# Normalize stage: double-buffered input chunks, in-place normalisation, and a reordered Vector engine program with the edge tables split in two

A Trainium2 kernel in raw Bass, reviewed for correctness before it was run.

## The reference

~~~python
import numpy as np
import jax
import jax.numpy as jnp
def _softmax(x, axis=-1):
    return jax.nn.softmax(x, axis=axis)
def _gelu(x):
    return jax.nn.gelu(x, approximate=True)
def _silu(x):
    return jax.nn.silu(x)
def _sigmoid(x):
    return jax.nn.sigmoid(x)
def _layernorm(x, axis=-1, eps=1e-05):
    m = jnp.mean(x, axis=axis, keepdims=True)
    v = jnp.var(x, axis=axis, keepdims=True)
    return (x - m) / jnp.sqrt(v + eps)
def _scatter_add(tgt, idx, src, axis=0):
    return tgt.at[idx].add(src)
def _segment_sum(src, seg, n):
    return jax.ops.segment_sum(src, seg, n)
kernel_name = 'mk_gps_d1_gnn_r8_9a852e'
def setup_inputs(seed: int=0):
    np.random.seed(seed)
    _w = jnp.asarray
    def _rec_inputs():
        import jax
        import jax.numpy as jnp
        _gk = jax.random.key(seed)
        x = -8.776e-05 + 1 * jax.random.normal(jax.random.fold_in(_gk, 1), (6250, 512), jnp.float32)
        src = jax.random.randint(jax.random.fold_in(_gk, 2), (100000,), 0, 6250, jnp.int32)
        dst = jnp.minimum((6250 * jax.random.uniform(jax.random.fold_in(_gk, 3), (100000,)) ** 2.0).astype(jnp.int32), 49999)
        _o = jnp.argsort(dst, stable=True)
        src = src[_o]
        dst = dst[_o]
        return (x, src, dst)
    x, src, dst = _rec_inputs()
    def _L0_gnn_setup():
        import jax, jax.numpy as jnp
        import numpy as np
        N_NODES = 1250
        N_EDGES = 20000
        IN_DIM = 512
        OUT_DIM = 512
        LN_EPS = 1e-05
        key = jax.random.key(seed)
        k_x, k_src, k_ws, k_wn = jax.random.split(key, 4)
        x = jax.random.normal(k_x, (N_NODES, IN_DIM), dtype=jnp.float32)
        edge_src = jax.random.randint(k_src, (N_EDGES,), 0, N_NODES, dtype=jnp.int32)
        edge_dst = jnp.repeat(jnp.arange(N_NODES, dtype=jnp.int32), N_EDGES // N_NODES)
        deg = jnp.full((N_NODES,), float(N_EDGES // N_NODES), dtype=jnp.float32)
        scale = 1.0 / np.sqrt(IN_DIM)
        W_self = jax.random.normal(k_ws, (OUT_DIM, IN_DIM), dtype=jnp.float32) * scale
        W_neigh = jax.random.normal(k_wn, (OUT_DIM, IN_DIM), dtype=jnp.float32) * scale
        bias = jnp.zeros((OUT_DIM,), dtype=jnp.float32)
        gamma = jnp.ones((OUT_DIM,), dtype=jnp.float32)
        beta = jnp.zeros((OUT_DIM,), dtype=jnp.float32)
        return {'x': x, 'edge_src': edge_src, 'edge_dst': edge_dst, 'deg': deg, 'W_self': W_self, 'W_neigh': W_neigh, 'bias': bias, 'gamma': gamma, 'beta': beta}
    _L0_gnn_all = _L0_gnn_setup()
    _L0_gnn_in = {k: v for k, v in _L0_gnn_all.items() if k in ('W_self', 'W_neigh', 'bias', 'gamma', 'beta')}
    del _L0_gnn_all
    def _L0_mix_setup():
        import jax, jax.numpy as jnp
        import numpy as np
        HEADS = 8
        DIM_HEAD = 64
        EPS = 1e-05
        def layer_norm(x, gamma):
            mu = jnp.mean(x, axis=-1, keepdims=True)
            var = jnp.var(x, axis=-1, keepdims=True)
            return (x - mu) * jax.lax.rsqrt(var + EPS) * gamma
        key = jax.random.key(seed)
        k1, k2, k3 = jax.random.split(key, 3)
        b, n, dim = (4, 2048, 512)
        hidden = HEADS * DIM_HEAD
        x = jax.random.normal(k1, (b, n, dim), dtype=jnp.float32)
        norm_gamma = jnp.ones((dim,), dtype=jnp.float32)
        w_qkv = jax.random.normal(k2, (hidden * 3, dim), dtype=jnp.float32) * dim ** (-0.5)
        w_out = jax.random.normal(k3, (dim, hidden), dtype=jnp.float32) * hidden ** (-0.5)
        out_gamma = jnp.ones((dim,), dtype=jnp.float32)
        return {'x': x, 'norm_gamma': norm_gamma, 'w_qkv': w_qkv, 'w_out': w_out, 'out_gamma': out_gamma}
    _L0_mix_all = _L0_mix_setup()
    _L0_mix_in = {k: v for k, v in _L0_mix_all.items() if k in ('norm_gamma', 'w_qkv', 'w_out', 'out_gamma')}
    del _L0_mix_all
    def _L0_ffn_setup():
        import jax, jax.numpy as jnp
        import numpy as np
        B, S, D, H, E = (4, 1024, 512, 256, 8)
        key = jax.random.key(seed)
        ks = jax.random.split(key, 7)
        scale = 1.0 / np.sqrt(D)
        return {'x': jax.random.normal(ks[0], (B, S, D), dtype=jnp.float32), 'Wg': jax.random.normal(ks[1], (D, E), dtype=jnp.float32) * scale, 'bg': jnp.zeros((E,), dtype=jnp.float32), 'W1': jax.random.normal(ks[2], (E, D, H), dtype=jnp.float32) * scale, 'b1': jnp.zeros((E, H), dtype=jnp.float32), 'W2': jax.random.normal(ks[3], (E, H, D), dtype=jnp.float32) * (1.0 / np.sqrt(H)), 'b2': jnp.zeros((E, D), dtype=jnp.float32)}
    _L0_ffn_all = _L0_ffn_setup()
    _L0_ffn_in = {k: v for k, v in _L0_ffn_all.items() if k in ('Wg', 'bg', 'W1', 'b1', 'W2', 'b2')}
    del _L0_ffn_all
    return {'x': x, 'src': src, 'dst': dst, 'L0_gnn_W_self': _L0_gnn_in['W_self'], 'L0_gnn_W_neigh': _L0_gnn_in['W_neigh'], 'L0_gnn_bias': _L0_gnn_in['bias'], 'L0_gnn_gamma': _L0_gnn_in['gamma'], 'L0_gnn_beta': _L0_gnn_in['beta'], 'L0_mix_norm_gamma': _L0_mix_in['norm_gamma'], 'L0_mix_w_qkv': _L0_mix_in['w_qkv'], 'L0_mix_w_out': _L0_mix_in['w_out'], 'L0_mix_out_gamma': _L0_mix_in['out_gamma'], 'L0_ffn_Wg': _L0_ffn_in['Wg'], 'L0_ffn_bg': _L0_ffn_in['bg'], 'L0_ffn_W1': _L0_ffn_in['W1'], 'L0_ffn_b1': _L0_ffn_in['b1'], 'L0_ffn_W2': _L0_ffn_in['W2'], 'L0_ffn_b2': _L0_ffn_in['b2']}
def reference(x, src, dst, L0_gnn_W_self, L0_gnn_W_neigh, L0_gnn_bias, L0_gnn_gamma, L0_gnn_beta, L0_mix_norm_gamma, L0_mix_w_qkv, L0_mix_w_out, L0_mix_out_gamma, L0_ffn_Wg, L0_ffn_bg, L0_ffn_W1, L0_ffn_b1, L0_ffn_W2, L0_ffn_b2):
    import jax
    import jax.numpy as jnp
    def _L0_gnn_ref(x, edge_src, edge_dst, deg, W_self, W_neigh, bias, gamma, beta):
        import jax, jax.numpy as jnp
        import numpy as np
        N_NODES = 1250
        N_EDGES = 20000
        IN_DIM = 512
        OUT_DIM = 512
        LN_EPS = 1e-05
        n = x.shape[0]
        h_self = jnp.einsum('nd,od->no', x, W_self)
        neigh_sum = jax.ops.segment_sum(x[edge_src], edge_dst, num_segments=n)
        neigh_mean = neigh_sum / jnp.maximum(deg, 1.0)[:, None]
        h_neigh = jnp.einsum('nd,od->no', neigh_mean, W_neigh)
        h = h_self + h_neigh + bias
        mu = jnp.mean(h, axis=-1, keepdims=True)
        var = jnp.mean(jnp.square(h - mu), axis=-1, keepdims=True)
        h = (h - mu) * jax.lax.rsqrt(var + LN_EPS)
        return h * gamma + beta
    def _L0_mix_ref(x, norm_gamma, w_qkv, w_out, out_gamma):
        import jax, jax.numpy as jnp
        import numpy as np
        HEADS = 8
        DIM_HEAD = 64
        EPS = 1e-05
        def layer_norm(x, gamma):
            mu = jnp.mean(x, axis=-1, keepdims=True)
            var = jnp.var(x, axis=-1, keepdims=True)
            return (x - mu) * jax.lax.rsqrt(var + EPS) * gamma
        b, n, dim = x.shape
        h, d = (HEADS, DIM_HEAD)
        scale = d ** (-0.5)
        x = layer_norm(x, norm_gamma)
        qkv = jnp.einsum('bnc,fc->bnf', x, w_qkv)
        q, k, v = jnp.split(qkv, 3, axis=-1)
        to_bhnd = lambda t: t.reshape(b, n, h, d).transpose(0, 2, 1, 3)
        q, k, v = (to_bhnd(q), to_bhnd(k), to_bhnd(v))
        q = jax.nn.softmax(q, axis=-1) * scale
        k = jax.nn.softmax(k, axis=-2)
        context = jnp.einsum('bhnd,bhne->bhde', k, v)
        out = jnp.einsum('bhde,bhnd->bhne', context, q)
        out = out.transpose(0, 2, 1, 3).reshape(b, n, h * d)
        out = jnp.einsum('bnf,cf->bnc', out, w_out)
        return layer_norm(out, out_gamma)
    def _L0_ffn_ref(x, Wg, bg, W1, b1, W2, b2):
        import jax, jax.numpy as jnp
        import numpy as np
        B, S, D, H, E = (4, 1024, 512, 256, 8)
        b, s, d = x.shape
        xf = x.reshape(-1, d)
        logits = xf @ Wg + bg
        scores = jax.nn.softmax(logits, axis=-1)
        top_s, top_i = jax.lax.top_k(scores, 1)
        idx = top_i[:, 0]
        sc = top_s[:, 0]
        n_experts = Wg.shape[1]
        out = jnp.zeros_like(xf)
        for e in range(n_experts):
            h = jax.nn.relu(xf @ W1[e] + b1[e]) @ W2[e] + b2[e]
            out = jnp.where((idx == e)[:, None], h, out)
        out = out * sc[:, None]
        return out.reshape(b, s, d)
    deg = jnp.maximum(jax.ops.segment_sum(jnp.ones(dst.shape, jnp.float32), dst, num_segments=6250), 1.0)
    xn = _layernorm(x, axis=-1)
    x = x + _L0_gnn_ref(xn, src, dst, deg, L0_gnn_W_self, L0_gnn_W_neigh, L0_gnn_bias, L0_gnn_gamma, L0_gnn_beta) + _L0_mix_ref(xn[None], L0_mix_norm_gamma, L0_mix_w_qkv, L0_mix_w_out, L0_mix_out_gamma)[0]
    x = x + _L0_ffn_ref(_layernorm(x, axis=-1)[None], L0_ffn_Wg, L0_ffn_bg, L0_ffn_W1, L0_ffn_b1, L0_ffn_W2, L0_ffn_b2)[0]
    return x
_drawn_inputs = setup_inputs
def setup_inputs(seed=0):
    import zlib
    import numpy as np
    out = dict(_drawn_inputs(seed))
    spreads = {'L0_gnn_bias': (0.0, 0.1),
     'L0_gnn_gamma': (1.0, 0.2),
     'L0_gnn_beta': (0.0, 0.1),
     'L0_mix_norm_gamma': (1.0, 0.2),
     'L0_mix_out_gamma': (1.0, 0.2),
     'L0_ffn_bg': (0.0, 0.1),
     'L0_ffn_b1': (0.0, 0.527),
     'L0_ffn_b2': (0.0, 0.364)}
    factors = {}
    for name, (base, spread) in spreads.items():
        noise = np.random.default_rng([zlib.crc32(name.encode()), seed]).standard_normal(out[name].shape)
        drawn = base * np.exp(spread * noise) if base else spread * noise
        out[name] = jnp.asarray(drawn.astype(out[name].dtype))
    for name, factor in factors.items():
        out[name] = (out[name] * factor).astype(out[name].dtype)
    return out
~~~

## The kernel before

This version passed the check below.

Parts that the change does not touch are left out, as marked.

~~~python
from contextlib import ExitStack
import numpy as np
import concourse.bass as bass
import concourse.mybir as mybir
F32, F16, I32 = mybir.dt.float32, mybir.dt.float16, mybir.dt.int32
ALU = mybir.AluOpType
ACT = mybir.ActivationFunctionType
AX = mybir.AxisListType
MAX_ALL = bass.bass_isa.ReduceOp.max
P = 128
N_NODES, DIM = 6250, 512
N_EDGES = 100000
HEADS, HEAD_DIM = 8, 64
PAIRS = HEADS // 2
EXPERTS, HIDDEN = 8, 256
EPS = 1e-5
TILES = -(-N_NODES // P)
ROWS = TILES * P
CHUNK = 7
CHUNKS = TILES // CHUNK
KC = DIM // P
GROUP = 2
GROUPS = -(-N_EDGES // (GROUP * P)) + 1
PACK = 3
G_PART = 98
G_BLOCKS = GROUPS // G_PART
ENTRIES = 441
PER_CHUNK = ENTRIES // CHUNKS
PIECE = 9
PER_STEP = 8
RING = 7
AHEAD = 3
XS = 2048.0
BIG = 1e30
X1W = 528
BUCKET = ROWS
XT = ROWS // P + EXPERTS - 1
UNROLL = 8
ROUNDS = 44
assert CHUNKS * CHUNK == TILES and G_PART * G_BLOCKS == GROUPS and PER_CHUNK * CHUNKS == ENTRIES
assert GROUPS + TILES - 1 <= ENTRIES
class Names:
    pass
class Memory:
# ... lines 45 to 51 left out
    def sb(self, name, shape, dtype=F32):
        return self.ctx.enter_context(self.nc.sbuf_tensor(f"{self.stage}_{name}", shape, dtype))
    def ps(self, name, shape, dtype=F32):
        return self.ctx.enter_context(self.nc.psum_tensor(f"{self.stage}_{name}", shape, dtype))
    def sem(self, name):
        self.named.append(self.nc.alloc_semaphore(name=f"{self.stage}_{name}"))
        return self.named[-1]
    def sems(self, name, n):
        return [self.sem(f"{name}{i}") for i in range(n)]
def flat(ap):
# ... lines 62 to 64 left out
def wait_past(eng, sem, count):
    if not (isinstance(count, int) and count <= 0):
        eng.wait_ge(sem, count)
def chunks(eng, body):
    body(0)
    with eng.Fori(1, CHUNKS) as c:
        body(c)
def in_turn(eng, total, unroll, lag, body):
    for t in range(unroll):
        body(t, t)
    with eng.Fori(1, total // unroll) as c:
        for i in range(unroll):
            body(unroll * c + i, i)
# ... lines 78 to 95 left out
def entry_memory(m):
    T = Names()
# ... lines 98 to 128 left out
                               start=(b == 0), stop=(b == G_BLOCKS - 1))
    return mm
def entry_values(dve, link, K, T):
    link(dve.tensor_tensor(T.wrow[:, :], T.wins[1][:, 0:ENTRIES], K.pos[0:1, 0:ENTRIES], ALU.mult))
    link(dve.tensor_tensor(T.wrow[:, :], T.wins[0][:, 0:ENTRIES], T.wrow[:, :], ALU.add))
    by = T.wrow[:, :].rearrange("p (a b) -> p a b", b=PACK)
    link(dve.scalar_tensor_tensor(out=T.pack[:, :], in0=by[:, :, 2], scalar=64.0, in1=by[:, :, 1],
                                  op0=ALU.mult, op1=ALU.add))
    link(dve.scalar_tensor_tensor(out=T.pack[:, :], in0=T.pack[:, :], scalar=64.0, in1=by[:, :, 0],
                                  op0=ALU.mult, op1=ALU.add))
    link(dve.tensor_copy(K.packs[:, :], T.pack[:, :]))
    for u in range(GROUP):
        link(dve.scalar_tensor_tensor(out=K.rel[:, u, 0:ENTRIES], in0=K.pos[:, 0:ENTRIES], scalar=-float(P),
                                      in1=T.nodes[u][:, 0:ENTRIES], op0=ALU.mult, op1=ALU.add))
        link(dve.tensor_copy(K.idx[:, :, u], T.nodes[GROUP + u][:, 0:ENTRIES]))
def windows(dve, K, m):
    word = dve.value_load(K.packs[0:1, bass.ds(m, 1)], min_val=0, max_val=64 ** PACK - 1)
    return [((word >> (6 * i)) & 63).with_bounds(min_val=0, max_val=TILES - 1) for i in range(PACK)]
def normalize(nc, K, D):
    with ExitStack() as ctx:
        m = Memory(nc, ctx, "normalize")
        x = m.sb("x", [P, CHUNK, DIM])
        xn = m.sb("xn", [P, CHUNK, DIM])
        halves = m.sb("halves", [P, CHUNK, 2, DIM], F16)
        stats = m.sb("stats", [P, CHUNK, 6])
        mv = m.sb("mv", [P, CHUNK, 2])
        sd = m.sb("sd", [P, CHUNK])
        veps = m.sb("veps", [P, CHUNK])
        scale = m.sb("scale", [P, CHUNK])
        shift = m.sb("shift", [P, CHUNK])
        var_all = m.sb("var_all", [P, TILES])
        inv_all = m.sb("inv_all", [P, TILES])
        sd_all = m.sb("sd_all", [P, TILES])
        staged = 3 * KC
        wq = flat(K.acc[:, 0:staged, :]).rearrange("p (a b) -> p a b", a=KC)
        gam = m.sb("gam", [P, KC])
        wmax = m.sb("wmax", [P, 1])
        wall = m.sb("wall", [P, 1])
        wscale = m.sb("wscale", [P, 1])
        wbits = m.sb("wbits", [P, 1], I32)
        unscale = m.sb("unscale", [P, 1])
        T = entry_memory(m)
        gwin = m.sb("gwin", [G_PART, 2, G_BLOCKS], I32)
        gcount = m.sb("gcount", [G_PART, G_BLOCKS])
        glast = m.sb("glast", [G_PART, G_BLOCKS])
        before = m.sb("before", [G_PART, G_BLOCKS])
        more, rounds_f = m.sb("more", [1, ROUNDS]), m.sb("rounds_f", [1, 1])
        oob = m.sb("oob", [P, (EXPERTS * BUCKET + P) // P], I32)
        psum_c = m.ps("psum_c", [P, 512])
        x_in, stored = m.sems("x_in", CHUNK), m.sems("stored", CHUNK)
        w_in, e_in, oob_st = m.sem("w_in"), m.sem("e_in"), m.sem("oob_st")
        x_free, stat_ok, mv_ok, veps_ok, sd_ok, inv_ok, scale_ok = (m.sem(s) for s in (
            "x_free", "stat_ok", "mv_ok", "veps_ok", "sd_ok", "inv_ok", "scale_ok"))
        hi_ok, lo_ok = m.sem("hi_ok"), m.sem("lo_ok")
        made, link_ok, wmax_ok, wall_ok = m.sem("made"), m.sem("link_ok"), m.sem("wmax_ok"), m.sem("wall_ok")
        split_ok, spare = m.sem("split_ok"), m.sem("spare")
        cnt_ok, prefix_ok, holds_ok, ent_ok = m.sem("cnt_ok"), m.sem("prefix_ok"), m.sem("holds_ok"), m.sem("ent_ok")
        var2_ok, sd2_ok = m.sem("var2_ok"), m.sem("sd2_ok")
        block = ctx.enter_context(nc.Block())
        @block.sync
        def _(sp):
            for i in range(CHUNK):
                sp.dma_start(x[:, i, :], D["x"][i * P:(i + 1) * P, :]).then_inc(x_in[i], 16)
            sp.dma_start(T.dst[:, :, :], D["dst"]).then_inc(e_in, 16)
            sp.dma_start(T.src[:, :, :], D["src"]).then_inc(e_in, 16)
            sp.dma_start(wq[:, :, :], D["wqkv"]).then_inc(w_in, 16)
            sp.dma_start(gam[:, :], D["norm_gamma"]).then_inc(w_in, 16)
            def store(c, i):
                sp.wait_ge(lo_ok, CHUNK * c + i + 1)
                sp.dma_start(D["table"][bass.ds((CHUNK * c + i) * P, P), :],
                             flat(halves[:, i, :, :])).then_inc(stored[i], 16)
            with sp.Fori(0, CHUNKS - 1) as c:
                for i in range(CHUNK):
                    sp.wait_ge(x_free, CHUNK * c + i + 1)
                    sp.dma_start(x[:, i, :], D["x"][bass.ds((CHUNK * (c + 1) + i) * P, P), :]).then_inc(x_in[i], 16)
                    store(c, i)
            for i in range(CHUNK):
                store(CHUNKS - 1, i)
            sp.wait_ge(made, 6)
            sp.dma_start(D["perm"].rearrange("(p a) b -> p (a b)", p=P), oob[:, :]).then_inc(oob_st, 16)
            for i in range(CHUNK):
                sp.wait_ge(stored[i], 16 * CHUNKS)
            sp.wait_ge(oob_st, 16)
        @block.gpsimd
        def _(pool):
            pool.memset(K.ident[:, :], 0.0).then_inc(made, 1)
            pool.memset(K.upper[:, :], 1.0).then_inc(made, 1)
            pool.memset(K.ones[:, :], 1.0).then_inc(made, 1)
            pool.memset(K.pad_bias[:, :], 0.0).then_inc(made, 1)
            pool.memset(oob[:, :], ROWS).then_inc(made, 1)
            pool.iota(K.pos[:, :], [[1, 512]], base=0, channel_multiplier=0,
                      allow_small_or_imprecise_dtypes=True).then_inc(made, 1)
            pool.wait_ge(made, 6)
            pool.affine_select(out=K.ident[:, :], in_=K.ident[:, :], compare_op=ALU.not_equal, fill=1.0, base=0,
                               pattern=[[-1, P]], channel_multiplier=1).then_inc(made, 1)
            pool.affine_select(out=K.upper[:, :], in_=K.upper[:, :], compare_op=ALU.is_gt, fill=0.0, base=0,
                               pattern=[[1, P]], channel_multiplier=-1).then_inc(made, 1)
            pool.affine_select(out=K.pad_bias[:, :], in_=K.pad_bias[:, :], compare_op=ALU.is_gt, fill=-BIG,
                               base=N_NODES, pattern=[[-P, TILES]], channel_multiplier=-1).then_inc(made, 1)
            pool.iota(K.node[:, :], [[0, 1]], base=0, channel_multiplier=1,
                      allow_small_or_imprecise_dtypes=True).then_inc(made, 1)
            pool.memset(K.deg[:, :], 0.0).then_inc(made, 1)
            pool.memset(K.kmax[:, :], -BIG).then_inc(made, 1)
            pool.memset(K.m_old[:, :], -BIG).then_inc(made, 1)
            pool.memset(K.context[:, :, :], 0.0).then_inc(made, 1)
            pool.wait_ge(wmax_ok, 1)
            pool.partition_all_reduce(wall[:, :], wmax[:, :], P, MAX_ALL).then_inc(wall_ok, 1)
            for t in range(staged, TILES):
                pool.memset(K.acc[:, t, :], 0.0).then_inc(made, 1)
            pool.wait_ge(split_ok, 1)
            for t in range(staged):
                pool.memset(K.acc[:, t, :], 0.0).then_inc(made, 1)
        @block.scalar
        def _(act):
            def tiles(c):
                act.wait_ge(veps_ok, c + 1)
                act.activation(sd[:, :], veps[:, :], ACT.Sqrt).then_inc(sd_ok, 1)
                act.wait_ge(scale_ok, c + 1)
                for i in range(CHUNK):
                    wait_past(act, stored[i], 16 * c)
                    act.activation(xn[:, i, :], x[:, i, :], ACT.Identity, bias=shift[:, i:i + 1],
                                   scale=scale[:, i:i + 1]).then_inc(x_free, 1)
                    act.wait_ge(x_free, CHUNK * c + i + 1)
                    act.copy(halves[:, i, 0, :], xn[:, i, :]).then_inc(hi_ok, 1)
            chunks(act, tiles)
            act.wait_ge(var2_ok, 1)
            act.activation(sd_all[:, :], inv_all[:, :], ACT.Sqrt).then_inc(sd2_ok, 1)
        @block.tensor
        def _(pe):
            pe.wait_ge(made, 9)
            pe.wait_ge(cnt_ok, 1)
            pe.matmul(psum_c[0:G_PART, 0:G_BLOCKS], K.upper[0:G_PART, 0:G_PART], gcount[:, :], start=True, stop=True)
            pe.matmul(psum_c[0:G_PART, G_BLOCKS:2 * G_BLOCKS], K.ones[0:G_PART, 0:G_PART], gcount[:, :],
                      start=True, stop=True).then_inc(prefix_ok, 1)
            pe.wait_ge(holds_ok, 1)
            mm = entry_sums(pe, T)
            mm.then_inc(ent_ok, 1)
        @block.vector
        def _(dve):
            done = [0]
            def link(ins):
                done[0] += 1
                ins.then_inc(link_ok, 1)
                dve.wait_ge(link_ok, done[0])
            def edge_tables():
                dve.wait_ge(e_in, 32)
                dve.wait_ge(made, 9)
                link(dve.memset(K.rel[:, :, ENTRIES:], -1.0))
                link(dve.tensor_reduce(gwin[:, 0, :], T.dst[:, :, :], AX.X, ALU.min))
                link(dve.tensor_reduce(gwin[:, 1, :], T.dst[:, :, :], AX.X, ALU.max))
                link(dve.tensor_scalar(gwin[:, :, :], gwin[:, :, :], 7, None, ALU.arith_shift_right))
                link(dve.tensor_copy(K.gfirst[:, :], gwin[:, 0, :]))
                link(dve.tensor_copy(glast[:, :], gwin[:, 1, :]))
                link(dve.tensor_tensor(gcount[:, :], glast[:, :], K.gfirst[:, :], ALU.subtract))
                dve.tensor_scalar(gcount[:, :], gcount[:, :], 1.0, None, ALU.add).then_inc(cnt_ok, 1)
                dve.wait_ge(prefix_ok, 1)
                link(dve.memset(before[:, 0:1], 0.0))
                for b in range(1, G_BLOCKS):
                    link(dve.tensor_tensor(before[:, b:b + 1], before[:, b - 1:b],
                                           psum_c[0:G_PART, G_BLOCKS + b - 1:G_BLOCKS + b], ALU.add))
                link(dve.tensor_tensor(K.gstart[:, :], before[:, :], psum_c[0:G_PART, 0:G_BLOCKS], ALU.add))
                link(dve.tensor_tensor(K.gend[:, :], K.gstart[:, :], gcount[:, :], ALU.add))
                entry_groups(dve, link, K, T).then_inc(holds_ok, 1)
                dve.wait_ge(ent_ok, 1)
                entry_values(dve, link, K, T)
                link(dve.tensor_tensor(before[:, 0:1], before[:, G_BLOCKS - 1:G_BLOCKS],
                                       psum_c[0:G_PART, 2 * G_BLOCKS - 1:2 * G_BLOCKS], ALU.add))
                link(dve.tensor_scalar(more[:, :], K.pos[0:1, 1:ROUNDS + 1], float(ENTRIES), before[0:1, 0:1],
                                       ALU.mult, ALU.is_lt))
                link(dve.tensor_reduce(rounds_f[:, :], more[:, :], AX.X, ALU.add))
                link(dve.tensor_copy(K.rounds[:, :], rounds_f[:, :]))
            def weights_max():
                dve.wait_ge(w_in, 32)
                for k in range(KC):
                    link(dve.tensor_scalar(wq[:, k, :], wq[:, k, :], gam[:, k:k + 1], None, ALU.mult))
                dve.tensor_reduce(wmax[:, :], flat(wq[:, :, :]), AX.X, ALU.max,
                                  apply_absolute_value=True).then_inc(wmax_ok, 1)
            def weights_split():
                dve.wait_ge(wall_ok, 1)
                power_of_two(dve, link, wscale[:, :], wall[:, :], unscale[:, :], wbits[:, :])
                link(dve.tensor_scalar(flat(K.wq_hi[:, :, :]), flat(wq[:, :, :]), wscale[:, :], None, ALU.mult))
                dve.scalar_tensor_tensor(out=flat(K.wq_lo[:, :, :]), in0=flat(wq[:, :, :]), scalar=wscale[:, :],
                                         in1=flat(K.wq_hi[:, :, :]), op0=ALU.mult, op1=ALU.subtract).then_inc(split_ok, 1)
            def tiles(c):
                for i in range(CHUNK):
                    dve.wait_ge(x_in[i], 16 * (c + 1))
                    dve.bn_stats(stats[:, i, :], x[:, i, :]).then_inc(stat_ok, 1)
                dve.wait_ge(stat_ok, CHUNK * (c + 1))
                dve.sem_inc(spare, 1)
                for i in range(CHUNK):
                    dve.bn_aggr(mv[:, i, :], stats[:, i, :]).then_inc(mv_ok, 1)
                dve.wait_ge(mv_ok, CHUNK * (c + 1))
                dve.tensor_scalar(veps[:, :], mv[:, :, 1], EPS, None, ALU.add).then_inc(veps_ok, 1)
                dve.tensor_copy(var_all[:, bass.ds(CHUNK * c, CHUNK)], mv[:, :, 1])
                dve.wait_ge(sd_ok, c + 1)
                dve.reciprocal(inv_all[:, bass.ds(CHUNK * c, CHUNK)], sd[:, :]).then_inc(inv_ok, 1)
                dve.wait_ge(inv_ok, 3 * c + 1)
                wait_past(dve, x_free, CHUNK * c)
                dve.tensor_scalar(scale[:, :], inv_all[:, bass.ds(CHUNK * c, CHUNK)], XS, None,
                                  ALU.mult).then_inc(inv_ok, 1)
                dve.wait_ge(inv_ok, 3 * c + 2)
                dve.tensor_tensor(shift[:, :], mv[:, :, 0], scale[:, :], ALU.mult).then_inc(inv_ok, 1)
                dve.wait_ge(inv_ok, 3 * c + 3)
                dve.tensor_scalar(shift[:, :], shift[:, :], -1.0, None, ALU.mult).then_inc(scale_ok, 1)
                for i in range(CHUNK):
                    dve.wait_ge(hi_ok, CHUNK * c + i + 1)
                    dve.tensor_tensor(halves[:, i, 1, :], xn[:, i, :], halves[:, i, 0, :],
                                      ALU.subtract).then_inc(lo_ok, 1)
            weights_max()
            chunks(dve, tiles)
            edge_tables()
            weights_split()
            link(dve.tensor_copy(K.scratch[:, 0:TILES], inv_all[:, :]))
            link(dve.tensor_tensor(inv_all[:, :], inv_all[:, :], K.scratch[:, 0:TILES], ALU.mult))
            link(dve.tensor_tensor(inv_all[:, :], inv_all[:, :], var_all[:, :], ALU.mult))
            dve.tensor_scalar(inv_all[:, :], inv_all[:, :], EPS, None, ALU.add).then_inc(var2_ok, 1)
            dve.wait_ge(sd2_ok, 1)
            link(dve.reciprocal(K.rq[:, :], sd_all[:, :]))
            link(dve.tensor_scalar(K.rq[:, :], K.rq[:, :], unscale[:, :], 1.0 / XS, ALU.mult, ALU.mult))
            link(dve.tensor_copy(K.ident16[:, :], K.ident[:, :]))
            link(dve.tensor_copy(K.iota16[:, :], K.pos[:, 0:P]))
            link(dve.tensor_copy(K.ones16[:, :], K.ones[:, 0:1]))
def aggregate(nc, K, D):
    with ExitStack() as ctx:
        m = Memory(nc, ctx, "aggregate")
        rows = m.sb("rows", [P, RING, GROUP, 2 * DIM], F16)
        picks = m.sb("picks", [P, RING, GROUP, P], F16)
        cols = m.sb("cols", [P, PER_CHUNK, GROUP], I32)
        xrow = m.sb("xrow", [P, 2 * KC, P], F16)
        x_t = m.sb("x_t", [P, 2 * KC, P], F16)
        q = m.sb("q", [P, HEADS, HEAD_DIM])
        q_exp = m.sb("q_exp", [P, HEADS, HEAD_DIM])
        q_top = m.sb("q_top", [P, HEADS])
        q_sum = m.sb("q_sum", [P, HEADS])
# ... lines 363 to 387 left out
        def _(sp):
            def chunk(c):
# ... lines 390 to 397 left out
                sp.dma_start(D["q"][bass.ds((CHUNK * c + CHUNK - 1) * P, P), :], flat(q[:, :, :])).then_inc(q_st, 16)
            chunks(sp, chunk)
            sp.wait_ge(q_st, 16 * TILES)
        @block.gpsimd
        def _(pool):
            pool.memset(vbuf[:, :, :, P:P + 1], 1.0).then_inc(ones_ok, 1)
            def chunk(c):
                for e in range(PER_CHUNK):
# ... lines 406 to 411 left out
                    for u in range(GROUP):
                        pool.indirect_dma_start(rows[:, slot, u, :], None, D["table"],
                                                bass.IndirectOffsetOnAxis(ap=cols[:, e, u:u + 1], axis=0)
                                                ).then_inc(g_in[slot], 16)
            chunks(pool, chunk)
        @block.tensor
        def _(pe):
# ... lines 419 to 490 left out
            pe.wait_ge(ones_ok, 1)
            chunks(pe, chunk)
        @block.scalar
        def _(act):
            def chunk(c):
                act.copy(rq[:, :], K.rq[:, bass.ds(CHUNK * c, CHUNK)]).then_inc(rq_ok, 1)
                act.copy(pad_bias[:, :], K.pad_bias[:, bass.ds(CHUNK * c, CHUNK)]).then_inc(rq_ok, 1)
                act.wait_ge(rq_ok, 2 * c + 2)
                for i in range(CHUNK):
                    t = CHUNK * c + i
                    act.wait_ge(tp_ok, t + 1)
                    wait_past(act, v_ok, t)
                    act.copy(x_t[:, :, :], tp[:, :, :]).then_inc(xt_ok, 1)
                    act.wait_ge(q_sub, t + 1)
                    act.activation(q_exp[:, :, :], q_exp[:, :, :], ACT.Exp, scale=rq[:, i:i + 1]).then_inc(q_exp_ok, 1)
                    act.wait_ge(k_ok, t + 1)
                    if i == 0:
                        wait_past(act, ct_ok, c)
                    act.activation(kbuf[:, i, :], bank_b[:, :], ACT.Identity, bias=pad_bias[:, i:i + 1],
                                   scale=rq[:, i:i + 1]).then_inc(k_in, 1)
                    act.wait_ge(v_ok, t + 1)
                    act.activation(vbuf[:, i, :, 0:P], bank_a[:, :].rearrange("p (a b) -> p a b", a=PAIRS), ACT.Copy,
                                   scale=rq[:, i:i + 1]).then_inc(v_in, 1)
                act.wait_ge(m_chain, 3 * c + 2)
                act.activation(decay[:, :], m_step[:, :], ACT.Exp).then_inc(decay_ok, 1)
                for i in range(CHUNK):
                    act.wait_ge(k_less, CHUNK * c + i + 1)
                    act.activation(kbuf[:, i, :], kbuf[:, i, :], ACT.Exp).then_inc(k_exp, 1)
            chunks(act, chunk)
        @block.vector
        def _(dve):
# ... lines 522 to 595 left out
            for e in range(AHEAD):
                pick(0, e)
            chunks(dve, chunk)
def next_round(nc, K, D):
    with ExitStack() as ctx:
        m = Memory(nc, ctx, "list")
        T = entry_memory(m)
# ... lines 603 to 613 left out
        def _(dve):
# ... lines 615 to 624 left out
            entry_values(dve, link, K, T)
    with ExitStack() as ctx:
        m = Memory(nc, ctx, "further")
        rows, picks = m.sb("rows", [P, GROUP, 2 * DIM], F16), m.sb("picks", [P, GROUP, P], F16)
# ... lines 629 to 634 left out
        def _(pool):
# ... lines 636 to 643 left out
            entry(0)
            with pool.Fori(1, ENTRIES) as n:
                entry(n)
        @block.tensor
        def _(pe):
# ... lines 649 to 659 left out
            entry(0)
            with pe.Fori(1, ENTRIES) as n:
                entry(n)
        @block.vector
        def _(dve):
# ... lines 665 to 678 left out
            pack(0)
            with dve.Fori(1, ENTRIES // PACK) as m:
                pack(m)
def fold(nc, K, D):
    with ExitStack() as ctx:
        m = Memory(nc, ctx, "fold")
        w32 = m.sb("w32", [P, 2, KC, DIM])
# ... lines 686 to 692 left out
        c2 = [m.ps(f"c2_{i}", [P, DIM]) for i in range(PAIRS)]
        w_in, o_in, v_in = m.sem("w_in"), m.sem("o_in"), m.sem("v_in")
        link_ok, wmax_ok, wall_ok = m.sem("link_ok"), m.sem("wmax_ok"), m.sem("wall_ok")
        heads_ok, tp_ok, heads_t_ok, c2_ok, c2_in = (m.sem(s) for s in ("heads_ok", "tp_ok", "heads_t_ok", "c2_ok", "c2_in"))
        block = ctx.enter_context(nc.Block())
        @block.sync
        def _(sp):
            sp.dma_start(w32[:, 0, :, :], D["w_self"]).then_inc(w_in, 16)
            sp.dma_start(w32[:, 1, :, :], D["w_neigh"]).then_inc(w_in, 16)
            sp.dma_start(wo[:, :, :], D["w_out"]).then_inc(o_in, 16)
            for i, name in enumerate(("bias", "gamma", "beta", "out_gamma")):
                sp.dma_start(K.vec[:, i, :], D[name].to_broadcast([P, DIM])).then_inc(v_in, 16)
            sp.dma_start(K.wg[:, :, :], D["w_gate"]).then_inc(v_in, 16)
# ... lines 706 to 723 left out
        def _(act):
            act.wait_ge(tp_ok, 1)
            act.copy(heads_t[:, :, :], tp[:, :, :]).then_inc(heads_t_ok, 1)
            act.wait_ge(c2_ok, 1)
            for p in range(PAIRS):
                act.copy(K.c2[:, p, :], c2[p][:, :]).then_inc(c2_in, 1)
        @block.vector
        def _(dve):
# ... lines 732 to 747 left out
            link(dve.tensor_scalar(K.falling[:, :], K.pos[:, 0:EXPERTS], -1.0, float(EXPERTS), ALU.mult, ALU.add))
            dve.wait_ge(w_in, 32)
            dve.tensor_reduce(wmax[:, :], w32[:, :, :, :].rearrange("p a b c -> p (a b c)"), AX.X, ALU.max,
                              apply_absolute_value=True).then_inc(wmax_ok, 1)
            dve.wait_ge(wall_ok, 1)
            power_of_two(dve, link, wscale[:, :], wall[:, :], K.unscale[:, :], wbits[:, :])
            link(dve.tensor_scalar(K.unscale[:, :], K.unscale[:, :], 1.0 / XS, None, ALU.mult))
            w = w32[:, :, :, :].rearrange("p a b c -> p (a b c)")
            hi, lo = (x[:, :, :, :].rearrange("p a b c -> p (a b c)") for x in (K.wn_hi, K.wn_lo))
            link(dve.tensor_scalar(hi, w, wscale[:, :], None, ALU.mult))
            link(dve.scalar_tensor_tensor(out=lo, in0=w, scalar=wscale[:, :], in1=hi, op0=ALU.mult, op1=ALU.subtract))
def mix(nc, K, D):
    with ExitStack() as ctx:
        m = Memory(nc, ctx, "mix")
        xrow, x_t = m.sb("xrow", [P, 2 * KC, P], F16), m.sb("x_t", [P, 3, 2 * KC, P], F16)
        qrow, q_t = m.sb("qrow", [P, KC, P]), m.sb("q_t", [P, 3, KC, P])
        mean, halves = m.sb("mean", [P, DIM]), m.sb("halves", [P, 2 * KC, P], F16)
        m_t = m.sb("m_t", [P, 3, 2 * KC, P], F16)
        xres = m.sb("xres", [P, DIM])
        h, hn, hg, on = (m.sb(s, [P, DIM]) for s in ("h", "hn", "hg", "on"))
        stats, mv = m.sb("stats", [P, 2, 6]), m.sb("mv", [P, 2, 2])
        rstd, sd, shift = m.sb("rstd", [P, 2]), m.sb("sd", [P, 2]), m.sb("shift", [P, 2])
        stats1, mv1, sd1 = m.sb("stats1", [P, 6]), m.sb("mv1", [P, 2]), m.sb("sd1", [P, 1])
        x1 = m.sb("x1", [P, CHUNK, X1W])
# ... lines 772 to 780 left out
        S = Names()
        S.ids_st = K.ids_st
        (S.xr_in, S.q_in, S.xres_in, S.tpx_ok, S.tpq_ok, S.tpm_ok, S.x_t_ok, S.q_t_ok, S.m_t_ok, S.mean_ok,
         S.hi_ok, S.lo_ok, S.g_ok, S.o_ok, S.h_ok, S.var_ok, S.sd_ok, S.norm_ok, S.hn_ok, S.on_ok, S.sum_ok,
         S.x1_ok, S.var1_ok, S.sd1_ok, S.norm1_ok, S.y_ok, S.tpy_ok, S.y_t_ok, S.lg_ok, S.hot_ok, S.rank_ok,
         S.slot_ok, S.chain_a, S.chain_b, S.chain_c, S.chain_d, S.x1_st, S.spare, S.ids_ok) = (
            m.sem(name) for name in (
             "xr_in q_in xres_in tpx_ok tpq_ok tpm_ok x_t_ok q_t_ok m_t_ok mean_ok hi_ok lo_ok g_ok o_ok h_ok "
             "var_ok sd_ok norm_ok hn_ok on_ok sum_ok x1_ok var1_ok sd1_ok norm1_ok y_ok tpy_ok y_t_ok lg_ok "
             "hot_ok rank_ok slot_ok chain_a chain_b chain_c chain_d x1_st spare ids_ok").split())
        LAG_GO, LAG_NORM, LAG_TAIL = 1, 2, 3
# ... lines 792 to 796 left out
        def _(sp):
            def load(t):
                wait_past(sp, S.tpx_ok, t)
                sp.dma_start(flat(xrow[:, :, :]), D["table"][bass.ds(t * P, P), :]).then_inc(S.xr_in, 16)
                wait_past(sp, S.tpq_ok, t)
                sp.dma_start(flat(qrow[:, :, :]), D["q"][bass.ds(t * P, P), :]).then_inc(S.q_in, 16)
            def body(t, i):
                if (a := stage(TILES, t, 0)) is not None:
                    load(a)
                if (a := stage(TILES, t, LAG_NORM)) is not None:
                    wait_past(sp, S.sum_ok, a)
# ... lines 808 to 832 left out
        def _(pe):
            def body(t, i):
# ... lines 835 to 852 left out
                if tile is not None:
                    pe.wait_ge(S.lo_ok, tile + 1)
                    wait_past(pe, S.m_t_ok, tile)
                    for k in range(2 * KC):
                        mm = pe.transpose(tpm[:, k, :], halves[:, k, :], K.ident16[:, :])
                    mm.then_inc(S.tpm_ok, 1)
                if tail is not None:
# ... lines 860 to 887 left out
        def _(act):
            def body(t, i):
                tile, norm, tail = (stage(TILES, t, n) for n in (0, LAG_NORM, LAG_TAIL))
                if tail is not None:
                    act.wait_ge(S.tpy_ok, tail + 1)
                    wait_past(act, S.lg_ok, tail)
                    act.copy(y_t[:, :, :], tpy[:, :, :]).then_inc(S.y_t_ok, 1)
                if tile is not None:
                    act.wait_ge(S.mean_ok, tile + 1)
                    wait_past(act, S.tpm_ok, tile)
                    act.copy(flat(halves[:, 0:KC, :]), mean[:, :]).then_inc(S.hi_ok, 1)
                    act.wait_ge(S.tpx_ok, tile + 1)
                    wait_past(act, S.g_ok, tile - 1)
                    act.copy(x_t[:, third(i), :, :], tpx[:, :, :]).then_inc(S.x_t_ok, 1)
                    act.wait_ge(S.tpq_ok, tile + 1)
                    wait_past(act, S.o_ok, tile - 1)
                    act.copy(q_t[:, third(i), :, :], tpq[:, :, :]).then_inc(S.q_t_ok, 1)
                if norm is not None:
                    n = (i - LAG_NORM) % CHUNK
                    act.wait_ge(S.var_ok, norm + 1)
                    act.activation(sd[:, :], rstd[:, :], ACT.Sqrt).then_inc(S.sd_ok, 1)
                    act.wait_ge(S.norm_ok, norm + 1)
                    wait_past(act, S.sum_ok, norm)
                    act.activation(hn[:, :], h[:, :], ACT.Identity, bias=shift[:, 0:1], scale=rstd[:, 0:1]).then_inc(S.hn_ok, 1)
                    act.activation(on[:, :], o[:, :], ACT.Identity, bias=shift[:, 1:2], scale=rstd[:, 1:2]).then_inc(S.on_ok, 1)
                    act.wait_ge(S.var1_ok, norm + 1)
                    act.activation(sd1[:, :], x1[:, n, DIM:DIM + 1], ACT.Sqrt).then_inc(S.sd1_ok, 1)
                    act.wait_ge(S.norm1_ok, norm + 1)
                    act.activation(y[:, n, :, :].rearrange("p a b -> p (a b)"), x1[:, n, 0:DIM], ACT.Identity,
                                   bias=x1[:, n, DIM + 1:DIM + 2], scale=x1[:, n, DIM:DIM + 1]).then_inc(S.y_ok, 1)
            in_turn(act, TILES, CHUNK, LAG_TAIL, body)
        @block.vector
        def _(dve):
# ... lines 921 to 923 left out
            def body(t, i):
                tile, norm, tail = (stage(TILES, t, n) for n in (0, LAG_NORM, LAG_TAIL))
                if tile is not None:
                    wait_past(dve, S.lo_ok, tile)
                    wait_past(dve, S.hi_ok, tile)
                    dve.tensor_scalar(mean[:, :], flat(K.acc[:, bass.ds(tile, 1), :]), K.deg[:, bass.ds(tile, 1)], None,
                                      ALU.mult).then_inc(S.mean_ok, 1)
                    dve.wait_ge(S.hi_ok, tile + 1)
                    dve.tensor_tensor(flat(halves[:, KC:, :]), mean[:, :], flat(halves[:, 0:KC, :]),
                                      ALU.subtract).then_inc(S.lo_ok, 1)
                if norm is not None:
# ... lines 935 to 939 left out
                    dve.wait_ge(S.h_ok, norm + 1)
                    dve.bn_stats(stats[:, 0, :], h[:, :])
                    dve.wait_ge(S.o_ok, norm + 1)
                    step(dve.bn_stats(stats[:, 1, :], o[:, :]))
                    dve.sem_inc(S.spare, 1)
                    dve.bn_aggr(mv[:, 0, :], stats[:, 0, :])
                    step(dve.bn_aggr(mv[:, 1, :], stats[:, 1, :]))
                    dve.tensor_scalar(rstd[:, :], mv[:, :, 1], EPS, None, ALU.add).then_inc(S.var_ok, 1)
                    dve.wait_ge(S.sd_ok, norm + 1)
                    step(dve.reciprocal(rstd[:, :], sd[:, :]))
                    step(dve.tensor_tensor(shift[:, :], mv[:, :, 0], rstd[:, :], ALU.mult))
                    dve.tensor_scalar(shift[:, :], shift[:, :], -1.0, None, ALU.mult).then_inc(S.norm_ok, 1)
                if tail is not None:
                    link = Chain(dve, S.chain_b, 4, tail)
# ... lines 954 to 970 left out
                if norm is not None:
                    dve.wait_ge(S.sum_ok, norm + 1)
                    dve.tensor_tensor(x1[:, n, 0:DIM], on[:, :], hg[:, :], ALU.add).then_inc(S.x1_ok, 1)
                    dve.wait_ge(S.x1_ok, norm + 1)
                    step(dve.bn_stats(stats1[:, :], x1[:, n, 0:DIM]))
                    dve.sem_inc(S.spare, 1)
                    step(dve.bn_aggr(mv1[:, :], stats1[:, :]))
# ... lines 978 to 995 left out
def experts(nc, K, D):
    U = UNROLL
    LAG_Y, LAG_TY, LAG_H, LAG_TH, LAG_F = range(5)
    with ExitStack() as ctx:
# ... lines 1000 to 1015 left out
        S = Names()
# ... lines 1017 to 1026 left out
        def _(sp):
            sp.dma_start(w1[:, :, :, :], D["w1"]).then_inc(S.w_in, 16)
            sp.dma_start(w2[:, :, :, :], D["w2"]).then_inc(S.w_in, 16)
            sp.dma_start(b1[:, :, :], D["b1"]).then_inc(S.b_in, 16)
            sp.dma_start(flat(b2[:, :, :]), D["b2"].to_broadcast([P, EXPERTS * DIM])).then_inc(S.b_in, 16)
# ... lines 1032 to 1070 left out
        def _(pe):
            def body(t, i):
# ... lines 1073 to 1095 left out
                if (a := stage(XT, t, LAG_F)) is not None:
# ... lines 1097 to 1103 left out
                    mm.then_inc(S.fp_ok, 1)
            pe.wait_ge(S.w_in, 32)
            pe.wait_ge(S.lots_ok, 1)
            in_turn(pe, XT, U, LAG_F, body)
        @block.scalar
        def _(act):
            def body(t, i):
                if (a := stage(XT, t, LAG_TY)) is not None:
                    b = (i - LAG_TY) % 2
                    act.wait_ge(S.tpy_ok, a + 1)
                    wait_past(act, S.hp_ok, a - 1)
                    act.copy(y_t[:, b, :, :], tpy[b][:, :, :]).then_inc(S.y_t_ok, 1)
                if (a := stage(XT, t, LAG_H)) is not None:
                    b = (i - LAG_H) % 2
                    act.wait_ge(S.hp_ok, a + 1)
                    wait_past(act, S.tph_ok, a - 1)
                    act.copy(h[:, b, :], hp[b][:, :]).then_inc(S.h_ok, 1)
                if (a := stage(XT, t, LAG_Y)) is not None:
                    act.wait_ge(rows_in[i], 16 * turns(a, i))
                    wait_past(act, S.tpy_ok, a - 1)
                    act.activation(y[:, i % 2, :, :].rearrange("p a b -> p (a b)"), rows[:, i, 0:DIM], ACT.Identity,
                                   bias=rows[:, i, DIM + 1:DIM + 2], scale=rows[:, i, DIM:DIM + 1]).then_inc(S.y_ok, 1)
                    wait_past(act, S.score_ok, a)
                    act.activation(ex[:, :], rows[:, i, DIM + 2:DIM + 2 + EXPERTS], ACT.Exp,
# ... lines 1128 to 1191 left out
def program(nc, D):
    with ExitStack() as ctx:
        m = Memory(nc, ctx, "all")
        K = Names()
# ... lines 1196 to 1273 left out
def kernel(**inputs):
# ... lines 1275 to 1278 left out
    D = {k: nc.dram_tensor(f"in_{k}", v.shape, mybir.dt.from_np(v.dtype), kind="ExternalInput").ap()
         for k, v in arrays.items()}
    for k, s, d in (("table", (ROWS, 2 * DIM), F16), ("q", (ROWS, DIM), F32), ("perm", (EXPERTS * BUCKET + P, 1), I32),
                    ("x1", (ROWS, X1W), F32)):
        D[k] = nc.dram_tensor(f"dram_{k}", s, d, kind="Internal").ap()
    D["out"] = nc.dram_tensor("out", (ROWS, DIM), F32, kind="ExternalOutput").ap()
# ... lines 1285 to 1288 left out
~~~

## The change

The change pipelines the first stage over chunk pairs. The input tile buffer gets two halves, normalisation is written back into it in place of a separate `xn`, and `scale` and `shift` get two copies, so the Vector engine can take the statistics of chunk c+1 while ScalarE normalises chunk c. Loads run two chunks ahead, each issued behind the store of the chunk that used the same half. The edge tables are split around the loop so that TensorE's entry sums run beneath it, and `weights_max` and `weights_split` move to places where their waits are covered.

~~~diff
--- before.py
+++ after.py
@@ -146,17 +146,16 @@
     return [((word >> (6 * i)) & 63).with_bounds(min_val=0, max_val=TILES - 1) for i in range(PACK)]
 def normalize(nc, K, D):
     with ExitStack() as ctx:
         m = Memory(nc, ctx, "normalize")
-        x = m.sb("x", [P, CHUNK, DIM])
-        xn = m.sb("xn", [P, CHUNK, DIM])
+        x = m.sb("x", [P, 2, CHUNK, DIM])
         halves = m.sb("halves", [P, CHUNK, 2, DIM], F16)
         stats = m.sb("stats", [P, CHUNK, 6])
         mv = m.sb("mv", [P, CHUNK, 2])
         sd = m.sb("sd", [P, CHUNK])
         veps = m.sb("veps", [P, CHUNK])
-        scale = m.sb("scale", [P, CHUNK])
-        shift = m.sb("shift", [P, CHUNK])
+        scale = m.sb("scale", [P, 2, CHUNK])
+        shift = m.sb("shift", [P, 2, CHUNK])
         var_all = m.sb("var_all", [P, TILES])
         inv_all = m.sb("inv_all", [P, TILES])
         sd_all = m.sb("sd_all", [P, TILES])
         staged = 3 * KC
@@ -174,37 +173,44 @@
         before = m.sb("before", [G_PART, G_BLOCKS])
         more, rounds_f = m.sb("more", [1, ROUNDS]), m.sb("rounds_f", [1, 1])
         oob = m.sb("oob", [P, (EXPERTS * BUCKET + P) // P], I32)
         psum_c = m.ps("psum_c", [P, 512])
-        x_in, stored = m.sems("x_in", CHUNK), m.sems("stored", CHUNK)
+        x_in, stored = m.sems("x_in", 2 * CHUNK), m.sems("stored", CHUNK)
         w_in, e_in, oob_st = m.sem("w_in"), m.sem("e_in"), m.sem("oob_st")
-        x_free, stat_ok, mv_ok, veps_ok, sd_ok, inv_ok, scale_ok = (m.sem(s) for s in (
-            "x_free", "stat_ok", "mv_ok", "veps_ok", "sd_ok", "inv_ok", "scale_ok"))
+        xn_ok, stat_ok, mv_ok, veps_ok, sd_ok, inv_ok, scale_ok = (m.sem(s) for s in (
+            "xn_ok", "stat_ok", "mv_ok", "veps_ok", "sd_ok", "inv_ok", "scale_ok"))
         hi_ok, lo_ok = m.sem("hi_ok"), m.sem("lo_ok")
         made, link_ok, wmax_ok, wall_ok = m.sem("made"), m.sem("link_ok"), m.sem("wmax_ok"), m.sem("wall_ok")
         split_ok, spare = m.sem("split_ok"), m.sem("spare")
         cnt_ok, prefix_ok, holds_ok, ent_ok = m.sem("cnt_ok"), m.sem("prefix_ok"), m.sem("holds_ok"), m.sem("ent_ok")
         var2_ok, sd2_ok = m.sem("var2_ok"), m.sem("sd2_ok")
         block = ctx.enter_context(nc.Block())
         @block.sync
         def _(sp):
-            for i in range(CHUNK):
-                sp.dma_start(x[:, i, :], D["x"][i * P:(i + 1) * P, :]).then_inc(x_in[i], 16)
             sp.dma_start(T.dst[:, :, :], D["dst"]).then_inc(e_in, 16)
             sp.dma_start(T.src[:, :, :], D["src"]).then_inc(e_in, 16)
-            sp.dma_start(wq[:, :, :], D["wqkv"]).then_inc(w_in, 16)
-            sp.dma_start(gam[:, :], D["norm_gamma"]).then_inc(w_in, 16)
+            def load(c, b, i):
+                sp.dma_start(x[:, b, i, :], D["x"][bass.ds((CHUNK * c + i) * P, P), :]).then_inc(x_in[CHUNK * b + i], 16)
             def store(c, i):
                 sp.wait_ge(lo_ok, CHUNK * c + i + 1)
                 sp.dma_start(D["table"][bass.ds((CHUNK * c + i) * P, P), :],
                              flat(halves[:, i, :, :])).then_inc(stored[i], 16)
-            with sp.Fori(0, CHUNKS - 1) as c:
+            for i in range(CHUNK):
+                load(0, 0, i)
+            sp.dma_start(wq[:, :, :], D["wqkv"]).then_inc(w_in, 16)
+            sp.dma_start(gam[:, :], D["norm_gamma"]).then_inc(w_in, 16)
+            for i in range(CHUNK):
+                load(1, 1, i)
+            with sp.Fori(0, CHUNKS // 2 - 1) as j:
+                for b in range(2):
+                    for i in range(CHUNK):
+                        store(2 * j + b, i)
+                        load(2 * j + b + 2, b, i)
+            for c in range(CHUNKS - 3, CHUNKS):
                 for i in range(CHUNK):
-                    sp.wait_ge(x_free, CHUNK * c + i + 1)
-                    sp.dma_start(x[:, i, :], D["x"][bass.ds((CHUNK * (c + 1) + i) * P, P), :]).then_inc(x_in[i], 16)
                     store(c, i)
-            for i in range(CHUNK):
-                store(CHUNKS - 1, i)
+                    if c + 2 < CHUNKS:
+                        load(c + 2, c % 2, i)
             sp.wait_ge(made, 6)
             sp.dma_start(D["perm"].rearrange("(p a) b -> p (a b)", p=P), oob[:, :]).then_inc(oob_st, 16)
             for i in range(CHUNK):
                 sp.wait_ge(stored[i], 16 * CHUNKS)
@@ -239,19 +245,22 @@
             for t in range(staged):
                 pool.memset(K.acc[:, t, :], 0.0).then_inc(made, 1)
         @block.scalar
         def _(act):
-            def tiles(c):
+            def tiles(c, b):
                 act.wait_ge(veps_ok, c + 1)
                 act.activation(sd[:, :], veps[:, :], ACT.Sqrt).then_inc(sd_ok, 1)
                 act.wait_ge(scale_ok, c + 1)
                 for i in range(CHUNK):
+                    act.activation(x[:, b, i, :], x[:, b, i, :], ACT.Identity, bias=shift[:, b, i:i + 1],
+                                   scale=scale[:, b, i:i + 1]).then_inc(xn_ok, 1)
                     wait_past(act, stored[i], 16 * c)
-                    act.activation(xn[:, i, :], x[:, i, :], ACT.Identity, bias=shift[:, i:i + 1],
-                                   scale=scale[:, i:i + 1]).then_inc(x_free, 1)
-                    act.wait_ge(x_free, CHUNK * c + i + 1)
-                    act.copy(halves[:, i, 0, :], xn[:, i, :]).then_inc(hi_ok, 1)
-            chunks(act, tiles)
+                    act.wait_ge(xn_ok, CHUNK * c + i + 1)
+                    act.copy(halves[:, i, 0, :], x[:, b, i, :]).then_inc(hi_ok, 1)
+            tiles(0, 0)
+            with act.Fori(0, CHUNKS // 2) as j:
+                tiles(2 * j + 1, 1)
+                tiles(2 * j + 2, 0)
             act.wait_ge(var2_ok, 1)
             act.activation(sd_all[:, :], inv_all[:, :], ACT.Sqrt).then_inc(sd2_ok, 1)
         @block.tensor
         def _(pe):
@@ -269,9 +278,9 @@
             def link(ins):
                 done[0] += 1
                 ins.then_inc(link_ok, 1)
                 dve.wait_ge(link_ok, done[0])
-            def edge_tables():
+            def edges_first():
                 dve.wait_ge(e_in, 32)
                 dve.wait_ge(made, 9)
                 link(dve.memset(K.rel[:, :, ENTRIES:], -1.0))
                 link(dve.tensor_reduce(gwin[:, 0, :], T.dst[:, :, :], AX.X, ALU.min))
@@ -288,8 +297,9 @@
                                            psum_c[0:G_PART, G_BLOCKS + b - 1:G_BLOCKS + b], ALU.add))
                 link(dve.tensor_tensor(K.gstart[:, :], before[:, :], psum_c[0:G_PART, 0:G_BLOCKS], ALU.add))
                 link(dve.tensor_tensor(K.gend[:, :], K.gstart[:, :], gcount[:, :], ALU.add))
                 entry_groups(dve, link, K, T).then_inc(holds_ok, 1)
+            def edges_last():
                 dve.wait_ge(ent_ok, 1)
                 entry_values(dve, link, K, T)
                 link(dve.tensor_tensor(before[:, 0:1], before[:, G_BLOCKS - 1:G_BLOCKS],
                                        psum_c[0:G_PART, 2 * G_BLOCKS - 1:2 * G_BLOCKS], ALU.add))
@@ -308,12 +318,12 @@
                 power_of_two(dve, link, wscale[:, :], wall[:, :], unscale[:, :], wbits[:, :])
                 link(dve.tensor_scalar(flat(K.wq_hi[:, :, :]), flat(wq[:, :, :]), wscale[:, :], None, ALU.mult))
                 dve.scalar_tensor_tensor(out=flat(K.wq_lo[:, :, :]), in0=flat(wq[:, :, :]), scalar=wscale[:, :],
                                          in1=flat(K.wq_hi[:, :, :]), op0=ALU.mult, op1=ALU.subtract).then_inc(split_ok, 1)
-            def tiles(c):
+            def statistics(c, b, k):
                 for i in range(CHUNK):
-                    dve.wait_ge(x_in[i], 16 * (c + 1))
-                    dve.bn_stats(stats[:, i, :], x[:, i, :]).then_inc(stat_ok, 1)
+                    dve.wait_ge(x_in[CHUNK * b + i], 16 * (k + 1))
+                    dve.bn_stats(stats[:, i, :], x[:, b, i, :]).then_inc(stat_ok, 1)
                 dve.wait_ge(stat_ok, CHUNK * (c + 1))
                 dve.sem_inc(spare, 1)
                 for i in range(CHUNK):
                     dve.bn_aggr(mv[:, i, :], stats[:, i, :]).then_inc(mv_ok, 1)
@@ -322,23 +332,30 @@
                 dve.tensor_copy(var_all[:, bass.ds(CHUNK * c, CHUNK)], mv[:, :, 1])
                 dve.wait_ge(sd_ok, c + 1)
                 dve.reciprocal(inv_all[:, bass.ds(CHUNK * c, CHUNK)], sd[:, :]).then_inc(inv_ok, 1)
                 dve.wait_ge(inv_ok, 3 * c + 1)
-                wait_past(dve, x_free, CHUNK * c)
-                dve.tensor_scalar(scale[:, :], inv_all[:, bass.ds(CHUNK * c, CHUNK)], XS, None,
+                dve.tensor_scalar(scale[:, b, :], inv_all[:, bass.ds(CHUNK * c, CHUNK)], XS, None,
                                   ALU.mult).then_inc(inv_ok, 1)
                 dve.wait_ge(inv_ok, 3 * c + 2)
-                dve.tensor_tensor(shift[:, :], mv[:, :, 0], scale[:, :], ALU.mult).then_inc(inv_ok, 1)
+                dve.tensor_tensor(shift[:, b, :], mv[:, :, 0], scale[:, b, :], ALU.mult).then_inc(inv_ok, 1)
                 dve.wait_ge(inv_ok, 3 * c + 3)
-                dve.tensor_scalar(shift[:, :], shift[:, :], -1.0, None, ALU.mult).then_inc(scale_ok, 1)
+                dve.tensor_scalar(shift[:, b, :], shift[:, b, :], -1.0, None, ALU.mult).then_inc(scale_ok, 1)
+            def low_halves(c, b):
                 for i in range(CHUNK):
                     dve.wait_ge(hi_ok, CHUNK * c + i + 1)
-                    dve.tensor_tensor(halves[:, i, 1, :], xn[:, i, :], halves[:, i, 0, :],
+                    dve.tensor_tensor(halves[:, i, 1, :], x[:, b, i, :], halves[:, i, 0, :],
                                       ALU.subtract).then_inc(lo_ok, 1)
+            edges_first()
+            statistics(0, 0, 0)
             weights_max()
-            chunks(dve, tiles)
-            edge_tables()
+            with dve.Fori(0, CHUNKS // 2) as j:
+                statistics(2 * j + 1, 1, j)
+                low_halves(2 * j, 0)
+                statistics(2 * j + 2, 0, j + 1)
+                low_halves(2 * j + 1, 1)
             weights_split()
+            low_halves(CHUNKS - 1, 0)
+            edges_last()
             link(dve.tensor_copy(K.scratch[:, 0:TILES], inv_all[:, :]))
             link(dve.tensor_tensor(inv_all[:, :], inv_all[:, :], K.scratch[:, 0:TILES], ALU.mult))
             link(dve.tensor_tensor(inv_all[:, :], inv_all[:, :], var_all[:, :], ALU.mult))
             dve.tensor_scalar(inv_all[:, :], inv_all[:, :], EPS, None, ALU.add).then_inc(var2_ok, 1)
~~~

## The check

The check is the build for the chip, then a run in the instruction-level simulator with its race detector on. The run must end, and the outputs must be finite and agree with the reference within bounds. The ways it can end:

A. it passes
B. a data race: two accesses to the same memory (SBUF, PSUM or DRAM) that nothing orders, a PSUM bank conflict among them
C. a semaphore race: a wait that different increments can meet, or an increment or clear that is not ordered with a wait and can change what the wait sees
D. deadlock or hang: instructions wait on each other for ever, whether the build finds the cycle, the simulator stops, or the run times out
E. NaN or inf turns up in an output or on the way
F. wrong values: finite, but they differ from the reference by more than the check allows
G. a read of memory that was never written or still holds another tile's data, or an access out of bounds
H. the build refuses the kernel: no space, an operand or instruction that the hardware rules do not allow, or a check of the builder such as low-precision accumulation
I. the chip stops the program with an error

## The review, before the run

Sizes: TILES is 49, CHUNK is 7 and CHUNKS is 7, so `CHUNKS // 2` is 3. The odd chunk count is what the peeling has to get right.

**Chunk coverage.**
- SP loads chunks 0 and 1 up front. `sp.Fori(0, 2)` stores 0..3 and loads 2..5. The static tail stores 4, 5, 6 and loads 6 into half `4 % 2 = 0`.
- ACT runs `tiles(0, 0)`, then 1..6 over three trips.
- DVE runs statistics for 0, then 1..6. It runs low halves for 0..5 in the loop and 6 afterwards.
- Every chunk occurs once on each engine, with parity equal to the buffer half.

**`x_in`.** Half 0 receives four loads (0, 2, 4, 6), and `16 * (k + 1)` with k = 0, j+1 ends at 64. Half 1 receives three, with k = j, and ends at 48. A slot's next load follows `lo_ok` of its previous chunk, which follows the earlier wait on the same semaphore. Two DMAs never share it in flight.

**`x` reuse.** `load(c+2, b, i)` stands behind `sp.wait_ge(lo_ok, CHUNK * c + i + 1)`. That subtract waited on `hi_ok`, and the ACT copy waited on `xn_ok`. Every reader and the in-place writer are therefore finished. ACT's in-place write follows `bn_stats` through `stat_ok`, `veps_ok` and `scale_ok`. Its input and output patterns are identical.

**`halves`.** ACT waits for `stored[i]` at 16c before the high copy. DVE writes the low half only after `hi_ok`. The late low halves cannot be overrun, because `stored` itself needs `lo_ok`.

**`scale` and `shift`.** The old `x_free` wait is gone. Half b is rewritten in `statistics(c+2)`, which follows `low_halves(c)`. That waited for all seven `hi_ok` of chunk c, and these come after the activations that read the half. For b = 0, `statistics(2*j+2)` follows `low_halves(2*j)`. For b = 1, the next trip's statistics follow `low_halves(2*j+1)`.

**`sd`, `veps`, `mv`, `stats`.** These are still single copies. The waits on `sd_ok` (c+1) and on `inv_ok` 3c+1..3c+3 finish every reader before the next statistics call. `inv_ok` still gets three increments per chunk.

**Deadlock.** `statistics(c+1)` needs ACT to finish tile c, which needs store c-1, which needs `low_halves(c-1)`. DVE has already issued that. Its load also stands behind store c-1. For the last chunk, `statistics(6)` needs `load(6)`, then store 4, then `low_halves(4)`, which comes just before it. `weights_split` waits only on Pool, which waits on `wmax_ok` from before the loop.

**Zero waits.** The new loops start at j = 0, but the smallest register-valued waits are 1 for `lo_ok` and `hi_ok` and 16 for `stored` and `x_in`. Largest slice: `7 * (2*2+2) = 42`, plus 7, which is exactly 49.

**Edge tables.** `edges_first` keeps its `e_in` and `made` waits. The old order gave these instructions no further Pool edge, so nothing they relied on has been lost. TensorE's entry sums now overlap the loop, but no loop instruction touches PSUM, and `edges_last` waits on `ent_ok`. `link` is called only outside the dynamic loops, so its Python count stays valid.

**Weights.** `wq` occupies `K.acc` rows 0..11. Pool clears them only after `split_ok`, and the earlier clears start at row 12.

**Space.** Two halves of `x` take 28 KiB, the same as the old `x` plus `xn`. `scale` and `shift` together add 56 bytes per partition. There are seven more semaphores, about 45 in this stage.

**Numerics.** The fp32 expression and the fp16 split are unchanged; only the destination of the normalised value differs.

Least trust: the unseen bodies of `entry_groups` and `entry_sums`, now running earlier and beside the loop, and the unseen SBUF total. The interfaces shown give neither a conflict.

A 91%, B 3%, C 1%, D 1%, E 0.5%, F 1%, G 0.5%, H 1.5%, I 0.5%.

Forecast: A.

## The result

The version passed the check.

## Why

The simulator run with its race detector passed. That settles this ordering for that run. The accounts of slips below are reasoned from the code and were not run.

**Input buffer `x`.** Normalisation now writes into `x`, so ScalarE's copy and the Vector engine's subtract both read it afterwards.
- `load(2 * j + b + 2, b, i)` stands in SP's program behind `sp.wait_ge(lo_ok, CHUNK * c + i + 1)`, inside `store`.
- The subtract that raises `lo_ok` waited for `hi_ok`, and the copy that raises `hi_ok` waited for `xn_ok`. The whole chain is over before the DMA overwrites the slot.
- Had the load been gated on `xn_ok`, as the old one was on `x_free`, it could have overwritten data that the copy and the subtract still needed.

**`x_in` counts.** There is one semaphore per half and slot.
- Half 0 receives chunks 0, 2, 4, 6, and `16 * (k + 1)` runs 16, 32, 48, 64.
- Half 1 receives chunks 1, 3, 5, and the waits run 16, 32, 48.
- Keeping the old `16 * (c + 1)` would have asked for 32 at chunk 1, where only 16 can have arrived (the next load into half 1 waits for store 1), and the stage would hang there.

**Order inside the Vector loop.** The body is `statistics(2 * j + 1, 1, j)`, `low_halves(2 * j, 0)`, `statistics(2 * j + 2, 0, j + 1)`, `low_halves(2 * j + 1, 1)`.
- The load of chunk 2j+2 stands behind the store of chunk 2j, which needs `low_halves(2 * j, 0)`. That call comes earlier in the Vector program than the statistics that wait for the load.
- Swapping the two middle calls would close a cycle: the Vector engine would wait on `x_in`, SP on `lo_ok`, and `lo_ok` would be raised only later by the same Vector engine.
- Loading chunk 1 before the loop breaks the first possible cycle, since `statistics(1)` precedes `low_halves(0)`.
- ScalarE's `wait_past(act, stored[i], 16 * c)` needs store c-1, whose low halves are always issued before `statistics(c+1)`.

**Odd chunk count.** CHUNKS is 7. SP stores 0 to 3 in its loop and 4, 5, 6 in its tail, with `load(6)` taking half `4 % 2`, which is 0. ScalarE peels chunk 0. The Vector engine peels `statistics(0, 0, 0)` in front and `low_halves(CHUNKS - 1, 0)` behind. A tail one chunk short would leave `stored[i]` below `16 * CHUNKS`, and SP would wait for ever.

**`scale` and `shift`.** Two things order their reuse. Half b is rewritten for chunk c+2 after `low_halves(c)` saw all of that chunk's `hi_ok`. In addition, `statistics(c+1)` waits for `sd_ok` at c+2, and ScalarE issues that Sqrt after all of tile c's activations.

**Split edge tables.** `edges_first` keeps its `e_in` and `made` waits, and `edges_last` keeps its `ent_ok` wait. `link` counts in Python and is called only outside the dynamic loops, so its targets remain true.

The body of `entry_groups` and all but the end of `entry_sums` are left out, so the safety of running the first earlier and the second beneath the loop rests on the pass rather than on a traced line. The evidence does not show whether the stage became faster, or whether single copies of `scale` and `shift` would also have passed.

## On a chip

No chip run is shown. The per-slot `x_in` semaphores, seen in the code, agree with the DMA page of the Trainium skill, which warns that two transfers in flight on one semaphore can satisfy a wait early. Still open are real timing and the error of the ScalarE Sqrt table, whose budget the skill's activation page calls loose.

## The review in hindsight

The forecast of A was right. The deciding step was the deadlock paragraph: for each `statistics(c+1)` it followed the need back through ScalarE's tile c and store c-1 to `low_halves(c-1)`, and found that call already issued. Counting `x_in` per half and listing every chunk per engine closed the other likely failures of a seven-chunk loop unrolled by two.

The `scale` and `shift` paragraph rests on `hi_ok` through `low_halves(c)` alone, which is sound. It leaves out a second ordering, which the deadlock paragraph implies when it says that `statistics(c+1)` needs ACT to finish tile c: `dve.wait_ge(sd_ok, c + 1)` already places these writes behind ScalarE's previous tile, because ScalarE issues its Sqrt for a chunk after that tile's activations. The same line also limits how far the statistics can run ahead of ScalarE.

Naming the left-out bodies of `entry_groups` and `entry_sums` as the least trusted place was fair, since no printed line could settle them.

## What to carry to other kernels

When a buffer is doubled and a loop is unrolled by two, list which chunks each engine handles in its prologue, loop and tail, and recount per half each semaphore that was split by half (here `x_in`), while those still shared by both halves keep their count over all chunks. When a result is written back in place, check that the next load waits for every reader of the new value, not just for the first consumer of the old one. When a load stands behind a store in one queue, check that the compute engine issues what the store needs before it waits for that load.
